# A change to a kernel

A Trainium2 kernel in raw Bass for eight cores. Each change is traced through the code before it is run; then its result is given, and at the end why.

## The inputs

From the reference program:

~~~python
kernel_name = 'mk_sandwich_d1_jaxref_1024_65b3a4'
def setup_inputs(seed: int = 0):
    np.random.seed(seed)
    _w = jnp.asarray
    def _L0_attn_setup():
        import jax, jax.numpy as jnp
        import numpy as np
        B, L, D = (32, 2048, 1024)
        key = jax.random.key(seed)
        ks = jax.random.split(key, 6)
        x = jax.random.normal(ks[0], (B, L, D), dtype=jnp.float32)
        lam0 = jax.random.uniform(ks[1], (D,), minval=0.7, maxval=0.9, dtype=jnp.float32)
        lambda_log = jnp.log(lam0)
        gamma = jnp.ones((D,), dtype=jnp.float32)
        scale = 1.0 / np.sqrt(D)
        W_in = jax.random.normal(ks[2], (D, D), dtype=jnp.float32) * scale
        b_in = jnp.zeros((D,), dtype=jnp.float32)
        W_out = jax.random.normal(ks[3], (D, D), dtype=jnp.float32) * scale
        b_out = jnp.zeros((D,), dtype=jnp.float32)
        return {'x': x, 'lambda_log': lambda_log, 'gamma': gamma, 'W_in': W_in, 'b_in': b_in, 'W_out': W_out, 'b_out': b_out}
    _L0_attn_in = _L0_attn_setup()
    def _L0_ffn_setup():
        import jax, jax.numpy as jnp
        import numpy as np
        EMBED_DIM = 1024
        HIDDEN = 4 * EMBED_DIM
        BATCH, SEQ = (4, 4096)
        EPS = 1e-05
        def _quant_weight(w):
            s = jnp.clip(jnp.mean(jnp.abs(w)), EPS, None)
            wq = jnp.clip(jnp.round(w / s), -1.0, 1.0) * s
            return w + jax.lax.stop_gradient(wq - w)
        def _quant_act(x):
            scale = 127.0 / jnp.clip(jnp.max(jnp.abs(x), axis=-1, keepdims=True), EPS, None)
            xq = jnp.clip(jnp.round(x * scale), -128.0, 127.0) / scale
            return x + jax.lax.stop_gradient(xq - x)
        def _bitlinear(x, w):
            return jnp.einsum('bsi,oi->bso', _quant_act(x), _quant_weight(w))
        key = jax.random.key(seed)
        k1, k2, k3 = jax.random.split(key, 3)
        x = jax.random.normal(k1, (BATCH, SEQ, EMBED_DIM), dtype=jnp.float32)
        w1 = jax.random.normal(k2, (HIDDEN, EMBED_DIM), dtype=jnp.float32) * (1.0 / np.sqrt(EMBED_DIM))
        w2 = jax.random.normal(k3, (EMBED_DIM, HIDDEN), dtype=jnp.float32) * (1.0 / np.sqrt(HIDDEN))
        return {'x': x, 'w1': w1, 'w2': w2}
    _L0_ffn_in = _L0_ffn_setup()
    _d = {
        "L0_attn_x": _L0_attn_in["x"],
        "L0_attn_lambda_log": _L0_attn_in["lambda_log"],
        "L0_attn_gamma": _L0_attn_in["gamma"],
        "L0_attn_W_in": _L0_attn_in["W_in"],
        "L0_attn_b_in": _L0_attn_in["b_in"],
        "L0_attn_W_out": _L0_attn_in["W_out"],
        "L0_attn_b_out": _L0_attn_in["b_out"],
        "L0_ffn_w1": _L0_ffn_in["w1"],
        "L0_ffn_w2": _L0_ffn_in["w2"],
    }
    _x0 = _d["L0_attn_x"]
    _d["L0_attn_x"] = jax.random.normal(jax.random.fold_in(jax.random.key(seed), 1), (32, 2048, 1024), dtype=_x0.dtype)
    del _x0
    return _d
~~~

## The kernel

This version passes the check below. Parts that the changes do not touch are left out, as marked.

~~~python
import contextlib
import numpy as np
import concourse.bass as bass
import concourse.mybir as mybir
from concourse.bass_utils import run_bass_kernel_spmd
F32 = mybir.dt.float32
F32R = mybir.dt.float32r
BF16 = mybir.dt.bfloat16
F16 = mybir.dt.float16
FP8 = mybir.dt.float8e4
ALU = mybir.AluOpType
AF = mybir.ActivationFunctionType
AX = mybir.AxisListType
NCORES = 8
EPS = 1e-5
MAGIC = 1536.0
def build_program(NB=4, L=2048, D=1024, H=4096):
    R = NB * L
    NT = R // 128
    TA = 512
    NBLK = R // TA
    TPB = TA // 128
    SEGB = L // TA
    DT = D // 128
    HT = H // 128
    NCH = D * H // (128 * 1024)
    nc = bass.Bass("TRN2", target_bir_lowering=False)
    x_d = nc.dram_tensor("x", [R, D], F32, kind="ExternalInput").ap()
    win_d = nc.dram_tensor("winT", [128, DT * D], F32, kind="ExternalInput").ap()
    wout_d = nc.dram_tensor("woutT", [128, DT * D], F32, kind="ExternalInput").ap()
    vec_d = nc.dram_tensor("vecs", [128, 3 * DT], F32, kind="ExternalInput").ap()
    bout_d = nc.dram_tensor("b_out", [128, D], F32, kind="ExternalInput").ap()
    w1_d = nc.dram_tensor("w1T", [128, DT * H], F32, kind="ExternalInput").ap()
    w2_d = nc.dram_tensor("w2T", [128, HT * D], F32, kind="ExternalInput").ap()
    id_d = nc.dram_tensor("ident", [128, 128], F32, kind="ExternalInput").ap()
    y_d = nc.dram_tensor("y", [R, D], F32, kind="ExternalOutput").ap()
    ao_d = nc.dram_tensor("aoscr", [R, D], F32, kind="Internal").ap()
    ABS2, TERN1, TERN2 = (16, 44), (18, 44), (44, 63)
    def spread(c, span):
        return span[0] + (c * (span[1] - span[0])) // NCH
    def abs_chunks(t):
        return [c for c in range(2 * NCH)
                if (c // 2 if c < NCH else spread(c - NCH, ABS2)) == t]
    def tern_chunks(t):
        return [q for q in range(2 * NCH)
                if spread(q % NCH, TERN1 if q < NCH else TERN2) == t]
    NS1, NS2 = 8, 3
    loads = []
    for t in range(TERN2[0]):
        loads += [("abs", a) for a in abs_chunks(t)]
        loads += [("tern", q) for q in tern_chunks(t)]
    load_no = {what: n for n, what in enumerate(loads)}
    SUMB = (4, 11)
    es = contextlib.ExitStack()
    with es:
        def sb(name, shape, dt, stack=es):
            return stack.enter_context(nc.sbuf_tensor(name, shape, dt))
        def ps(name, shape, stack):
            return stack.enter_context(nc.psum_tensor(name, shape, F32))
        def S(name):
            return es.enter_context(nc.semaphore(name))
# ... lines 62 to 107 left out
        with contextlib.ExitStack() as st:
            wi_stg = sb("wi_stg", [128, DT * D], F32, st)
            stg = [sb(f"stg{i}", [128, 1024], F32, st) for i in range(NS1)]
        w1q = sb("w1q", [128, DT * H], FP8)
        w2q = sb("w2q", [128, HT * D], FP8)
        with contextlib.ExitStack() as pa:
            xr = [sb(f"xr{i}", [128, D], F32, pa) for i in range(4)]
            wst = [sb(f"wst{i}", [128, 1024], F32, pa) for i in range(3)]
            lnT = sb("lnT", [128, DT * TA], F32R, pa)
# ... lines 117 to 119 left out
            gu = [sb(f"gu{i}", [128, TA], F32, pa) for i in range(2)]
            ao = [sb(f"ao{i}", [128, D], F32, pa) for i in range(2)]
            pst = [ps(f"pst{i}", [128, 512], pa) for i in range(2)]
            psu = [ps(f"psu{i}", [128, TA], pa) for i in range(2)]
            psa = [ps(f"psa{i}", [128, D], pa) for i in range(2)]
        xb = [None, None]
        ab = [None, None]
        lb = [None, None]
        r2 = [None] * 6
        xb[0] = sb("xb0", [128, D], F32)
        ab[0] = sb("ab0", [128, D], F32)
        lb[0] = sb("lb0", [128, D], F32)
        cb = sb("cb", [128, D], F32)
        y16 = sb("y16", [128, H], F16)
        r2[5] = sb("r2_5", [128, D], F32)
        xb[1] = sb("xb1", [128, D], F32)
        ab[1] = sb("ab1", [128, D], F32)
        lb[1] = sb("lb1", [128, D], F32)
        for i in range(5):
            r2[i] = sb(f"r2_{i}", [128, D], F32)
        qdT = [sb(f"qdT{i}", [128, D], BF16) for i in range(2)]
        qd = [sb(f"qd{i}", [128, D], BF16) for i in range(2)]
        q16 = sb("q16", [128, D], F16)
        pad1 = sb("pad1", [128, 1536], F32)
        hb = sb("hb", [128, H], F32)
        qh = sb("qh", [128, H], BF16)
        qhT = [sb(f"qhT{i}", [128, H], BF16) for i in range(2)]
        t4 = [sb(f"t4_{i}", [128, D], F32) for i in range(2)]
        psh = [ps(f"psh{i}", [128, 1024], es) for i in range(3)]
        psf = ps("psf", [128, D], es)
        lnT3 = lnT[:].rearrange("p (k t) -> p k t", k=DT)
        yT3 = yT[:].rearrange("p (k t) -> p k t", k=DT)
        winT4 = winT[:].rearrange("p (k j m) -> p k j m", k=DT, j=DT)
        woutT3 = woutT[:].rearrange("p (k d) -> p k d", k=DT)
        w1q3 = w1q[:].rearrange("p (j h) -> p j h", j=DT)
        w2q3 = w2q[:].rearrange("p (i d) -> p i d", i=HT)
        qdT3 = [q[:].rearrange("p (j t) -> p j t", j=DT) for q in qdT]
        qhT3 = [q[:].rearrange("p (i t) -> p i t", i=HT) for q in qhT]
        vec_ld = S("vec_ld")
        id_ld = S("id_ld")
        bout_ld = S("bout_ld")
        wi_ld = [S(f"wi_ld{k}") for k in range(DT)]
        wo_ld = [S(f"wo_ld{k}") for k in range(DT)]
        x_ld = [S(f"x_ld{i}") for i in range(4)]
        stg_ld = [S(f"stg_ld{i}") for i in range(NS1)]
        wst_ld = [S(f"wst_ld{i}") for i in range(NS2)]
        ao_st = [S(f"ao_st{i}") for i in range(2)]
        xb_ld = [S(f"xb_ld{i}") for i in range(2)]
        ab_ld = [S(f"ab_ld{i}") for i in range(2)]
        qdT_ld = [S(f"qdT_ld{i}") for i in range(2)]
        qhT_ld = [[S(f"qhT_ld{i}{h}") for h in range(2)] for i in range(2)]
        y_st = [S(f"y_st{i}") for i in range(2)]
        s_cst = S("s_cst")
        s_lam = S("s_lam")
        s_gb = S("s_gb")
# ... lines 175 to 184 left out
        s_gu = S("s_gu")
        s_y = S("s_y")
        s_a = S("s_a")
        s_ao = S("s_ao")
        s_abs = S("s_abs")
        s_red = S("s_red")
# ... lines 191 to 221 left out
        blk = es.enter_context(nc.Block())
        def rows(t):
            return slice(128 * t, 128 * (t + 1))
        @blk.gpsimd
        def _(g):
            pm = 0
            g.memset(ones[:], 1.0)
            g.memset(magic[:], MAGIC)
            g.memset(zerov[:], 0.0)
            g.memset(mxh[:], EPS)
            g.memset(mhalf[:], -0.5).then_inc(s_cst)
            for t in range(4):
                g.dma_start(xr[t][:], x_d[rows(t), :]).then_inc(x_ld[t], 16)
            g.wait_ge(s_cst, 1)
            def stats1(t):
                nonlocal pm
                g.wait_ge(s_st1, t + 1)
                i = t % 4
                g.tensor_scalar(ve1[:, i:i + 1], mv1[:, 2 * i + 1:2 * i + 2], EPS, None,
                                op0=ALU.add).then_inc(s_pm)
                pm += 1
                g.wait_ge(s_pm, pm)
                g.tensor_tensor(rstd1[:, t:t + 1], ve1[:, i:i + 1], mhalf[:],
                                op=ALU.pow).then_inc(s_pm)
                pm += 1
                g.wait_ge(s_pm, pm)
                g.tensor_scalar(nb1[:, t:t + 1], mv1[:, 2 * i:2 * i + 1],
                                rstd1[:, t:t + 1], -1.0, op0=ALU.mult,
                                op1=ALU.mult).then_inc(s_rs1)
            def load_x(t):
                g.wait_ge(s_tp, 2 * (t - 3))
                g.dma_start(xr[t % 4][:], x_d[rows(t), :]).then_inc(x_ld[t % 4], 16)
            def store_ao(t):
                g.wait_ge(s_ao, t + 1)
                g.dma_start(ao_d[rows(t), :], ao[t % 2][:]).then_inc(ao_st[t % 2], 16)
            for t in range(TPB):
                stats1(t)
            for t in range(TPB):
                load_x(TPB + t)
            stats1(TPB)
            stats1(TPB + 1)
            for b in range(NBLK - 1):
                n1 = TPB * (b + 1)
                n2 = TPB * (b + 2)
                stats1(n1 + 2)
                stats1(n1 + 3)
                if b + 2 < NBLK:
                    load_x(n2)
                    load_x(n2 + 1)
                    load_x(n2 + 2)
                store_ao(TPB * b)
                if b + 2 < NBLK:
                    load_x(n2 + 3)
                store_ao(TPB * b + 1)
                if b + 2 < NBLK:
                    stats1(n2)
                store_ao(TPB * b + 2)
                if b + 2 < NBLK:
                    stats1(n2 + 1)
                store_ao(TPB * b + 3)
            def stats2(t):
                nonlocal pm
                i = t % 2
                g.wait_ge(s_st2, t + 1)
                g.tensor_scalar(ve2[:, i:i + 1], mv2[:, 2 * i + 1:2 * i + 2], EPS, None,
                                op0=ALU.add).then_inc(s_pm)
                pm += 1
                g.wait_ge(s_pm, pm)
                if t >= 2:
                    g.wait_ge(s_t2, t - 1)
                g.tensor_tensor(rstd2[:, i:i + 1], ve2[:, i:i + 1], mhalf[:],
                                op=ALU.pow).then_inc(s_pm)
                pm += 1
                g.wait_ge(s_pm, pm)
                g.tensor_scalar(nb2[:, i:i + 1], mv2[:, 2 * i:2 * i + 1],
                                rstd2[:, i:i + 1], -1.0, op0=ALU.mult,
                                op1=ALU.mult).then_inc(s_rs2)
            def stats3(t):
                nonlocal pm
                i = t % 2
                g.wait_ge(s_st3, t + 1)
                g.tensor_scalar(ve3[:, i:i + 1], mv3[:, 2 * i + 1:2 * i + 2], EPS, None,
                                op0=ALU.add).then_inc(s_pm)
                pm += 1
                g.wait_ge(s_pm, pm)
                if t >= 2:
                    g.wait_ge(s_m3, 4 * (t - 1))
                g.tensor_tensor(rstd3[:, i:i + 1], ve3[:, i:i + 1], mhalf[:], op=ALU.pow)
                if t >= 2:
                    g.wait_ge(s_c, t - 1)
                g.tensor_scalar(nm3[:, i:i + 1], mv3[:, 2 * i:2 * i + 1], -1.0, None,
                                op0=ALU.mult).then_inc(s_rs3)
# ... lines 314 to 338 left out
            def load_xa(t):
                if t >= 2:
                    g.wait_ge(s_r2, t - 1)
                elif t == 0:
                    g.wait_ge(s_tp, 2 * NT)
                else:
                    g.wait_ge(s_u, DT * NBLK)
                g.wait_ge(ao_st[t % 2], 16 * (t // 2 + 1))
                g.dma_start(xb[t % 2][:], x_d[rows(t), :]).then_inc(xb_ld[t % 2], 16)
                g.dma_start(ab[t % 2][:], ao_d[rows(t), :]).then_inc(ab_ld[t % 2], 16)
            def store_y(t):
                g.wait_ge(s_out, t + 1)
                g.dma_start(y_d[rows(t), :], t4[t % 2][:]).then_inc(y_st[t % 2], 16)
            load_xa(0)
            stats2(0)
            load_xa(1)
            store_ao(NT - 4)
            stats3(0)
            store_ao(NT - 3)
            load_xa(2)
            stats2(1)
            store_ao(NT - 2)
            stats3(1)
            store_ao(NT - 1)
            for s in range(NT + 3):
                if s + 3 < NT:
                    load_xa(s + 3)
                if 0 <= s - 3:
                    statsf(s - 3)
                    store_y(s - 3)
                if s + 2 < NT:
                    stats2(s + 2)
                    stats3(s + 2)
            g.wait_ge(y_st[0], 16 * (NT // 2))
            g.wait_ge(y_st[1], 16 * (NT // 2))
        @blk.sync
        def _(s):
            for k in range(DT):
                s.dma_start(wi_stg[:, 1024 * k:1024 * (k + 1)],
                            win_d[:, 1024 * k:1024 * (k + 1)]).then_inc(wi_ld[k], 16)
            for k in range(DT):
                s.dma_start(stg[k][:], wout_d[:, 1024 * k:1024 * (k + 1)]
                            ).then_inc(wo_ld[k], 16)
            for n, (what, c) in enumerate(loads):
                if n < NS1:
                    s.wait_ge(s_woc, n + 1)
                elif loads[n - NS1][0] == "abs":
                    s.wait_ge(s_abs, loads[n - NS1][1] + 1)
                else:
                    s.wait_ge(s_tern, loads[n - NS1][1] + 1)
                src = w1_d if c < NCH else w2_d
                cc = c % NCH
                s.dma_start(stg[n % NS1][:], src[:, 1024 * cc:1024 * (cc + 1)]
                            ).then_inc(stg_ld[n % NS1], 16)
            for c in range(NCH):
                if c >= NS2:
                    s.wait_ge(s_tern, NCH + c - NS2 + 1)
                s.dma_start(wst[c % NS2][:], w2_d[:, 1024 * c:1024 * (c + 1)]
                            ).then_inc(wst_ld[c % NS2], 16)
            def transpose_qd(t):
                s.wait_ge(s_qd, t + 1)
                if t >= 2:
                    s.wait_ge(s_h, 4 * (t - 1))
                s.dma_start_transpose(qdT3[t % 2], qd[t % 2][:]
                                      ).then_inc(qdT_ld[t % 2], 16)
            def transpose_qh(t):
                for hf in range(2):
                    s.wait_ge(s_qh, 2 * t + hf + 1)
                    if t >= 2:
                        s.wait_ge(s_f, t - 1)
                    s.dma_start_transpose(
                        qhT3[t % 2][:, 16 * hf:16 * (hf + 1), :],
                        qh[:, 2048 * hf:2048 * (hf + 1)]
                    ).then_inc(qhT_ld[t % 2][hf], 16)
            transpose_qd(0)
            for sl in range(NT + 1):
                if sl >= 1:
                    transpose_qh(sl - 1)
                if sl + 1 < NT:
                    transpose_qd(sl + 1)
        @blk.tensor
        def _(t):
            def transposes(ta):
                t.wait_ge(s_ln1, ta + 1)
                for hf in range(2):
                    grp = 2 * ta + hf
                    if grp >= 2:
                        t.wait_ge(s_lte, grp - 1)
                    mm = None
                    for r in range(4):
                        k = 4 * hf + r
                        mm = t.transpose(pst[hf][:, 128 * r:128 * (r + 1)],
                                         xr[ta % 4][:, 128 * k:128 * (k + 1)], ident[:])
                    mm.then_inc(s_tp)
            def w_out(b, tt):
                ta = TPB * b + tt
                if ta >= 2:
                    t.wait_ge(s_ao, ta - 1)
                mm = None
                for k in range(DT):
                    for hf in range(2):
                        mm = t.matmul(psa[ta % 2][:, 512 * hf:512 * (hf + 1)],
                                      yT3[:, k, 128 * tt:128 * (tt + 1)],
                                      woutT3[:, k, 512 * hf:512 * (hf + 1)],
                                      start=(k == 0), stop=(k == DT - 1))
                mm.then_inc(s_a)
            t.wait_ge(id_ld, 16)
            for tt in range(TPB):
                transposes(tt)
            for b in range(NBLK):
                t.wait_ge(s_lte, 2 * TPB * (b + 1))
                for k in range(DT):
# ... lines 451 to 455 left out
                    mm = None
                    for j in range(DT):
                        mm = t.matmul(psu[c % 2][:], winT4[:, k, j, :], lnT3[:, j, :],
                                      start=(j == 0), stop=(j == DT - 1))
                    mm.then_inc(s_u)
                if b in SUMB:
                    w = SUMB.index(b)
                    t.wait_ge(s_red, w + 1)
                    t.matmul(pst[0][:, 0:1], ones[:], rsum[:, w:w + 1],
                             start=True, stop=True).then_inc(s_sum)
                    t.wait_ge(s_sc, w + 1)
                if b + 1 < NBLK:
                    transposes(TPB * (b + 1))
                    transposes(TPB * (b + 1) + 1)
                if b == 0:
                    t.wait_ge(s_woc, DT)
                t.wait_ge(s_y, DT * (b + 1))
                w_out(b, 0)
                if b + 1 < NBLK:
                    transposes(TPB * (b + 1) + 2)
                w_out(b, 1)
                if b + 1 < NBLK:
                    transposes(TPB * (b + 1) + 3)
                w_out(b, 2)
                w_out(b, 3)
            def ffn1(ta):
                t.wait_ge(qdT_ld[ta % 2], 16 * (ta // 2 + 1))
                for c in range(4):
                    q = 4 * ta + c
                    if q >= 3:
                        t.wait_ge(s_gel, q - 2)
                    if q == 2:
                        t.wait_ge(s_ao, NT)
                    mm = None
                    for j in range(DT):
                        for hf in range(2):
                            mm = t.matmul(
                                psh[q % 3][:, 512 * hf:512 * (hf + 1)], qdT3[ta % 2][:, j, :],
                                w1q3[:, j, 1024 * c + 512 * hf:1024 * c + 512 * (hf + 1)],
                                start=(j == 0), stop=(j == DT - 1))
                    mm.then_inc(s_h)
# ... lines 497 to 510 left out
                mm.then_inc(s_f)
            t.wait_ge(s_tern, 2 * NCH)
            for s in range(NT + 2):
                if s < NT:
                    ffn1(s)
                if s >= 2:
                    ffn2(s - 2)
        @blk.vector
        def _(v):
            def stats1(t):
                o = 12 * (t % 2)
                v.wait_ge(x_ld[t % 4], 16 * (t // 4 + 1))
                if t >= 2:
                    v.wait_ge(s_st1, t - 1)
                v.bn_stats(bn1[:, o:o + 6], xr[t % 4][:, 0:512])
                v.bn_stats(bn1[:, o + 6:o + 12], xr[t % 4][:, 512:1024]).then_inc(s_bn1)
                v.wait_ge(s_bn1, t + 1)
                if t >= 4:
                    v.wait_ge(s_rs1, t - 3)
                i = t % 4
                v.bn_aggr(mv1[:, 2 * i:2 * i + 2], bn1[:, o:o + 12]).then_inc(s_st1)
            def scan(b, k):
                c = DT * b + k
                v.wait_ge(s_gu, c + 1)
                if b >= 1:
                    v.wait_ge(s_y, c - DT + 1)
                init = 0.0 if b % SEGB == 0 else yT3[:, k, TA - 1:TA]
                v.tensor_tensor_scan(yT3[:, k, :], lamx[:, k:k + 1].to_broadcast([128, TA]),
                                     gu[c % 2][:], init, op0=ALU.mult,
                                     op1=ALU.add).then_inc(s_y)
            def ternary(q):
                v.wait_ge(s_thr, q // NCH + 1)
                if q < NCH:
                    n = load_no["tern", q]
                    src = stg[n % NS1]
                    dst = w1q[:, 1024 * q:1024 * (q + 1)]
                    v.wait_ge(stg_ld[n % NS1], 16 * (n // NS1 + 1))
                else:
                    c = q - NCH
                    src = wst[c % NS2]
                    dst = w2q[:, 1024 * c:1024 * (c + 1)]
                    v.wait_ge(wst_ld[c % NS2], 16 * (c // NS2 + 1))
                i = q // NCH
                v.tensor_scalar(dst, src[:], thr[:, i:i + 1], None, op0=ALU.is_gt,
                                saturate=False).then_inc(s_gt)
                v.wait_ge(s_gt, q + 1)
                v.scalar_tensor_tensor(dst, src[:], nthr[:, i:i + 1], dst, op0=ALU.is_lt,
                                       op1=ALU.subtract, reverse1=True,
                                       saturate=False).then_inc(s_tern)
            v.wait_ge(vec_ld, 16)
            v.tensor_tensor(gbv[:], vecs[:, DT:2 * DT], vecs[:, 2 * DT:3 * DT],
                            op=ALU.mult).then_inc(s_gb)
            v.wait_ge(s_lam, 1)
            for t in range(TPB):
                stats1(t)
            for k in range(DT):
                v.wait_ge(wi_ld[k], 16)
                v.tensor_copy(winT[:, 1024 * k:1024 * (k + 1)],
                              wi_stg[:, 1024 * k:1024 * (k + 1)]).then_inc(s_wic)
            stats1(TPB)
            stats1(TPB + 1)
            for b in range(NBLK - 1):
                n1 = TPB * (b + 1)
                n2 = TPB * (b + 2)
                if b in SUMB:
                    i = SUMB.index(b)
                    v.wait_ge(s_abs, NCH * (i + 1))
                    v.tensor_reduce(rsum[:, i:i + 1], racc[:, NCH * i:NCH * (i + 1)],
                                    axis=AX.X, op=ALU.add).then_inc(s_red)
                scan(b, 0)
                scan(b, 1)
                stats1(n1 + 2)
                scan(b, 2)
                scan(b, 3)
                stats1(n1 + 3)
                for k in range(4, DT):
                    scan(b, k)
                if b in SUMB:
                    i = SUMB.index(b)
                    v.wait_ge(s_sum, i + 1)
                    v.tensor_scalar(sw[:, i:i + 1], pst[0][:, 0:1], 1.0 / (D * H), EPS,
                                    op0=ALU.mult, op1=ALU.max).then_inc(s_sc)
                    v.wait_ge(s_sc, i + 1)
                    v.tensor_scalar(thr[:, i:i + 1], sw[:, i:i + 1], 0.5, None,
                                    op0=ALU.mult)
                    v.tensor_scalar(nthr[:, i:i + 1], sw[:, i:i + 1], -0.5, None,
                                    op0=ALU.mult).then_inc(s_thr)
                for tt in range(TPB):
                    for q in tern_chunks(TPB * b + tt):
                        if q == 0:
                            v.wait_ge(s_wic, DT)
                        if q == NCH:
                            v.wait_ge(s_abs, 2 * NCH)
                            v.wait_ge(s_tern, NCH)
                        ternary(q)
                if b + 2 < NBLK:
                    stats1(n2)
                    stats1(n2 + 1)
            def residual(t):
                i = t % 2
                o = 12 * i
                v.wait_ge(ab_ld[i], 16 * (t // 2 + 1))
                v.tensor_tensor(ab[i][:], ab[i][:], bout[:], op=ALU.add).then_inc(s_ab)
                v.wait_ge(s_ab, t + 1)
                v.wait_ge(s_l1b, t + 1)
                v.tensor_tensor(ab[i][:], ab[i][:], lb[i][:], op=ALU.add).then_inc(s_at)
                v.wait_ge(s_at, t + 1)
                v.bn_stats(bn2[:, o:o + 6], ab[i][:, 0:512])
                v.bn_stats(bn2[:, o + 6:o + 12], ab[i][:, 512:1024]).then_inc(s_bn2)
                v.wait_ge(s_bn2, t + 1)
                if t >= 2:
                    v.wait_ge(s_rs2, t - 1)
                v.bn_aggr(mv2[:, 2 * i:2 * i + 2], bn2[:, o:o + 12]).then_inc(s_st2)
            def r2_of(t):
                i = t % 2
                o = 12 * i
                v.wait_ge(s_t2, t + 1)
                if t >= 6:
                    v.wait_ge(s_out, t - 5)
                v.tensor_tensor(r2[t % 6][:], lb[i][:], xb[i][:], op=ALU.add).then_inc(s_r2)
                v.wait_ge(s_r2, t + 1)
                v.bn_stats(bn3[:, o:o + 6], r2[t % 6][:, 0:512])
                v.bn_stats(bn3[:, o + 6:o + 12], r2[t % 6][:, 512:1024]).then_inc(s_bn3)
                v.wait_ge(s_bn3, t + 1)
                if t >= 2:
                    v.wait_ge(s_rs3, t - 1)
                v.bn_aggr(mv3[:, 2 * i:2 * i + 2], bn3[:, o:o + 12]).then_inc(s_st3)
            def scale3(t):
                i = t % 2
                v.wait_ge(s_c, t + 1)
                v.tensor_reduce(mx3[:, i:i + 1], cb[:], axis=AX.X, op=ALU.max,
                                apply_absolute_value=True).then_inc(s_m3)
                v.wait_ge(s_m3, 4 * t + 1)
                v.tensor_scalar(cl3[:, i:i + 1], mx3[:, i:i + 1], rstd3[:, i:i + 1], EPS,
                                op0=ALU.mult, op1=ALU.max).then_inc(s_m3)
                v.wait_ge(s_m3, 4 * t + 2)
                v.tensor_scalar(g3[:, t % 4:t % 4 + 1], cl3[:, i:i + 1], sw[:, 0:1],
                                1.0 / 127.0, op0=ALU.mult, op1=ALU.mult)
                v.reciprocal(iv3[:, i:i + 1], cl3[:, i:i + 1]).then_inc(s_m3)
                v.wait_ge(s_m3, 4 * t + 3)
                v.tensor_scalar(a3[:, i:i + 1], iv3[:, i:i + 1], 127.0, rstd3[:, i:i + 1],
                                op0=ALU.mult, op1=ALU.mult).then_inc(s_m3)
            def quant3(t):
                v.wait_ge(s_q16, t + 1)
                if t >= 2:
                    v.wait_ge(qdT_ld[t % 2], 16 * (t // 2))
                v.tensor_scalar(qd[t % 2][:], q16[:], -MAGIC, None,
                                op0=ALU.add).then_inc(s_qd)
            def max_h(t, c):
                v.wait_ge(s_gel, 4 * t + c + 1)
                if c == 0 and t >= 1:
                    v.wait_ge(s_mh, 8 * t)
                v.tensor_reduce(mxh[:, c:c + 1], hb[:, 1024 * c:1024 * (c + 1)], axis=AX.X,
                                op=ALU.max, apply_absolute_value=True).then_inc(s_mh)
# ... lines 665 to 679 left out
            def quant4(t, hf):
                v.wait_ge(s_y16, 2 * t + hf + 1)
                if t >= 1:
                    v.wait_ge(qhT_ld[(t - 1) % 2][hf], 16 * ((t - 1) // 2 + 1))
                sl = slice(2048 * hf, 2048 * (hf + 1))
                v.tensor_scalar(qh[:, sl], y16[:, sl], -MAGIC, None,
                                op0=ALU.add).then_inc(s_qh)
            def stats_f(t):
                i = t % 2
                o = 12 * i
                v.wait_ge(s_f, t + 1)
                v.bn_stats(bnf[:, o:o + 6], psf[:, 0:512])
                v.bn_stats(bnf[:, o + 6:o + 12], psf[:, 512:1024]).then_inc(s_bnf)
                v.wait_ge(s_bnf, t + 1)
                if t >= 2:
                    v.wait_ge(s_rsf, t - 1)
                v.bn_aggr(mvf[:, 2 * i:2 * i + 2], bnf[:, o:o + 12]).then_inc(s_stf)
            def out(t):
                v.wait_ge(s_t4, t + 1)
                v.tensor_tensor(t4[t % 2][:], t4[t % 2][:], r2[t % 6][:],
                                op=ALU.add).then_inc(s_out)
            v.wait_ge(bout_ld, 16)
            v.wait_ge(s_cst, 1)
            scan(NBLK - 1, 0)
            scan(NBLK - 1, 1)
            scan(NBLK - 1, 2)
            residual(0)
            for k in range(3, DT):
                scan(NBLK - 1, k)
            r2_of(0)
            for tt in range(TPB):
                for q in tern_chunks(NT - TPB + tt):
                    ternary(q)
            scale3(0)
            residual(1)
            quant3(0)
            r2_of(1)
            for s in range(NT + 3):
                if s >= 3:
                    stats_f(s - 3)
                if s + 1 < NT:
                    scale3(s + 1)
                if s < NT:
                    max_h(s, 0)
                if s >= 3:
                    out(s - 3)
                if s + 1 < NT:
                    quant3(s + 1)
                if s < NT:
                    max_h(s, 1)
                if s + 2 < NT:
                    residual(s + 2)
                if s < NT:
                    max_h(s, 2)
                    max_h(s, 3)
                    scale4(s)
                if s + 2 < NT:
                    r2_of(s + 2)
                if s < NT:
                    quant4(s, 0)
                    quant4(s, 1)
        @blk.scalar
        def _(a):
            a.dma_start(ident[:], id_d).then_inc(id_ld, 16)
            a.dma_start(vecs[:], vec_d).then_inc(vec_ld, 16)
            a.dma_start(bout[:], bout_d).then_inc(bout_ld, 16)
            a.wait_ge(s_cst, 1)
            a.wait_ge(vec_ld, 16)
            a.activation(lamx[:], vecs[:, 0:DT], AF.Exp, bias=zerov[:],
                         scale=1.0).then_inc(s_lam)
            def ln1(t):
                a.wait_ge(s_rs1, t + 1)
                a.activation(xr[t % 4][:], xr[t % 4][:], AF.Identity, bias=nb1[:, t:t + 1],
                             scale=rstd1[:, t:t + 1]).then_inc(s_ln1)
            def evac(t):
                tt = t % TPB
                for hf in range(2):
                    a.wait_ge(s_tp, 2 * t + hf + 1)
                    a.activation(
                        lnT3[:, 4 * hf:4 * hf + 4, 128 * tt:128 * (tt + 1)],
                        pst[hf][:].rearrange("p (q r) -> p q r", q=4),
                        AF.Identity, bias=zerov[:], scale=1.0).then_inc(s_lte)
            def gamma_u(b, k):
                c = DT * b + k
                a.wait_ge(s_u, c + 1)
                if c >= 2:
                    a.wait_ge(s_y, c - 1)
                a.activation(gu[c % 2][:], psu[c % 2][:], AF.Identity, bias=gbv[:, k:k + 1],
                             scale=vecs[:, DT + k:DT + k + 1]).then_inc(s_gu)
            def abs_sum(c):
                n = load_no["abs", c]
                a.wait_ge(stg_ld[n % NS1], 16 * (n // NS1 + 1))
                a.activation(stg[n % NS1][:], stg[n % NS1][:], AF.Abs, bias=zerov[:],
                             scale=1.0, accum_out=racc[:, c:c + 1]).then_inc(s_abs)
            def attn_out(t):
                a.wait_ge(s_a, t + 1)
                if t >= 2:
                    a.wait_ge(ao_st[t % 2], 16 * (t // 2))
                a.activation(ao[t % 2][:], psa[t % 2][:], AF.Identity, bias=zerov[:],
                             scale=1.0).then_inc(s_ao)
            def w_out_copy(k):
                a.wait_ge(wo_ld[k], 16)
                a.activation(woutT[:, 1024 * k:1024 * (k + 1)],
                             stg[k][:], AF.Identity, bias=zerov[:], scale=1.0).then_inc(s_woc)
            for t in range(TPB):
                ln1(t)
                evac(t)
            a.wait_ge(s_gb, 1)
            for b in range(NBLK - 1):
                n1 = TPB * (b + 1)
                ch = [c for tt in range(TPB) for c in abs_chunks(TPB * b + tt)]
                half = len(ch) // 2
                gamma_u(b, 0)
                gamma_u(b, 1)
                ln1(n1)
                gamma_u(b, 2)
                ln1(n1 + 1)
                gamma_u(b, 3)
                gamma_u(b, 4)
                if b == 0:
                    for k in range(DT):
                        w_out_copy(k)
                ln1(n1 + 2)
                gamma_u(b, 5)
                for c in ch[:half]:
                    abs_sum(c)
                gamma_u(b, 6)
                ln1(n1 + 3)
                gamma_u(b, 7)
                evac(n1)
                evac(n1 + 1)
                for c in ch[half:half + 2]:
                    abs_sum(c)
                attn_out(n1 - 4)
                evac(n1 + 2)
                for c in ch[half + 2:half + 3]:
                    abs_sum(c)
                attn_out(n1 - 3)
                evac(n1 + 3)
                for c in ch[half + 3:]:
                    abs_sum(c)
                attn_out(n1 - 2)
                attn_out(n1 - 1)
            def ln1_again(t):
                a.wait_ge(xb_ld[t % 2], 16 * (t // 2 + 1))
                if t >= 2:
                    a.wait_ge(s_r2, t - 1)
                a.activation(lb[t % 2][:], xb[t % 2][:], AF.Identity, bias=nb1[:, t:t + 1],
                             scale=rstd1[:, t:t + 1]).then_inc(s_l1b)
            def ln2(t):
                i = t % 2
                a.wait_ge(s_rs2, t + 1)
                a.activation(lb[i][:], ab[i][:], AF.Identity, bias=nb2[:, i:i + 1],
                             scale=rstd2[:, i:i + 1]).then_inc(s_t2)
            def centre(t):
                i = t % 2
                a.wait_ge(s_rs3, t + 1)
                if t >= 1:
                    a.wait_ge(s_q16, t)
                a.activation(cb[:], r2[t % 6][:], AF.Identity, bias=nm3[:, i:i + 1],
                             scale=1.0).then_inc(s_c)
            def round3(t):
                a.wait_ge(s_m3, 4 * t + 4)
                if t >= 1:
                    a.wait_ge(s_qd, t)
                a.activation(q16[:], cb[:], AF.Identity, bias=magic[:],
                             scale=a3[:, t % 2:t % 2 + 1]).then_inc(s_q16)
            def gelu(t, c):
                q = 4 * t + c
                a.wait_ge(s_h, q + 1)
                if t >= 1 and c == 0:
                    a.wait_ge(s_y16, 2 * t)
                a.activation(hb[:, 1024 * c:1024 * (c + 1)], psh[q % 3][:], AF.Gelu,
                             bias=zerov[:], scale=g3[:, t % 4:t % 4 + 1]).then_inc(s_gel)
            def round4(t, hf):
                sl = slice(2048 * hf, 2048 * (hf + 1))
                a.wait_ge(s_mh, 8 * t + 7)
                if t >= 1:
                    a.wait_ge(s_qh, 2 * (t - 1) + hf + 1)
                a.activation(y16[:, sl], hb[:, sl], AF.Identity, bias=magic[:],
                             scale=a4[:, t % 2:t % 2 + 1]).then_inc(s_y16)
            def ln4(t):
                i = t % 2
                a.wait_ge(s_rsf, t + 1)
                if t >= 2:
                    a.wait_ge(y_st[i], 16 * (t // 2))
                a.activation(t4[i][:], psf[:], AF.Identity, bias=B4[:, i:i + 1],
                             scale=A4[:, i:i + 1]).then_inc(s_t4)
            gamma_u(NBLK - 1, 0)
            gamma_u(NBLK - 1, 1)
            ln1_again(0)
            for k in range(2, 6):
                gamma_u(NBLK - 1, k)
            ln2(0)
            gamma_u(NBLK - 1, 6)
            gamma_u(NBLK - 1, 7)
            attn_out(NT - 4)
            centre(0)
            ln1_again(1)
            attn_out(NT - 3)
            round3(0)
            ln2(1)
            attn_out(NT - 2)
            attn_out(NT - 1)
            for s in range(NT + 3):
                if s + 1 < NT:
                    centre(s + 1)
                if s < NT:
                    gelu(s, 0)
                if s >= 3:
                    ln4(s - 3)
                if s + 1 < NT:
                    round3(s + 1)
                if s < NT:
                    gelu(s, 1)
                if s + 2 < NT:
# ... lines 896 to 905 left out
_NC_CACHE = {}
def kernel(L0_attn_x, L0_attn_lambda_log, L0_attn_gamma, L0_attn_W_in,
# ... lines 908 to 914 left out
    DT, HT = Df // 128, Hf // 128
# ... lines 916 to 919 left out
    def vec(a):
        return np.asarray(a, dtype=np.float32).reshape(DT, 128).T
# ... lines 922 to 951 left out
~~~

## The check

Each version is built for the chip and then run in the instruction-level simulator with its race detector on. The run must end, and the outputs must be finite and agree with the reference within bounds. A version can fail by a data race, a semaphore race, a deadlock, NaN or inf, wrong values, a read of memory that it has not written, or a refusal by the build. The simulator fills memory that was never written with NaN and refuses most reads of bytes that still belong to an earlier tile. The race detector takes semaphore waits and drains, with what follows from them, as order. Queue order serves between TensorE's matmuls and transposes, except in the row-tile case below; on another engine it does not order a compute instruction's write after an earlier compute instruction's read, whatever the distance. It also counts as data races, when nothing orders them, two engines on one PSUM bank and 32-partition quadrant, reads included; two matmuls from different row tiles of one tiling mode into one bank and quadrant; and two Pool instructions in which different Q7 cores both read or both write the same 16 partitions, the cores being counted from each operand's start partition. A wait on an engine's compute instruction covers its earlier compute instructions. Most reads of SBUF or PSUM bytes last written under another tensor's name are refused, padding included.

## Change 1, to the kernel above

~~~diff
--- before.py
+++ after.py
@@ -35,7 +35,7 @@
     id_d = nc.dram_tensor("ident", [128, 128], F32, kind="ExternalInput").ap()
     y_d = nc.dram_tensor("y", [R, D], F32, kind="ExternalOutput").ap()
     ao_d = nc.dram_tensor("aoscr", [R, D], F32, kind="Internal").ap()
-    ABS2, TERN1, TERN2 = (16, 44), (18, 44), (44, 63)
+    ABS2, TERN1, TERN2 = (16, 44), (18, 44), (44, 60)
     def spread(c, span):
         return span[0] + (c * (span[1] - span[0])) // NCH
     def abs_chunks(t):
@@ -45,6 +45,7 @@
         return [q for q in range(2 * NCH)
                 if spread(q % NCH, TERN1 if q < NCH else TERN2) == t]
     NS1, NS2 = 8, 3
+    FLIGHT = 3
     loads = []
     for t in range(TERN2[0]):
         loads += [("abs", a) for a in abs_chunks(t)]
@@ -131,11 +132,11 @@
         lb[0] = sb("lb0", [128, D], F32)
         cb = sb("cb", [128, D], F32)
         y16 = sb("y16", [128, H], F16)
-        r2[5] = sb("r2_5", [128, D], F32)
+        r2[0] = sb("r2_0", [128, D], F32)
         xb[1] = sb("xb1", [128, D], F32)
         ab[1] = sb("ab1", [128, D], F32)
         lb[1] = sb("lb1", [128, D], F32)
-        for i in range(5):
+        for i in range(1, 6):
             r2[i] = sb(f"r2_{i}", [128, D], F32)
         qdT = [sb(f"qdT{i}", [128, D], BF16) for i in range(2)]
         qd = [sb(f"qd{i}", [128, D], BF16) for i in range(2)]
@@ -160,6 +161,7 @@
         bout_ld = S("bout_ld")
         wi_ld = [S(f"wi_ld{k}") for k in range(DT)]
         wo_ld = [S(f"wo_ld{k}") for k in range(DT)]
+        x0_ld = [S(f"x0_ld{i}") for i in range(4)]
         x_ld = [S(f"x_ld{i}") for i in range(4)]
         stg_ld = [S(f"stg_ld{i}") for i in range(NS1)]
         wst_ld = [S(f"wst_ld{i}") for i in range(NS2)]
@@ -230,8 +232,6 @@
             g.memset(zerov[:], 0.0)
             g.memset(mxh[:], EPS)
             g.memset(mhalf[:], -0.5).then_inc(s_cst)
-            for t in range(4):
-                g.dma_start(xr[t][:], x_d[rows(t), :]).then_inc(x_ld[t], 16)
             g.wait_ge(s_cst, 1)
             def stats1(t):
                 nonlocal pm
@@ -251,34 +251,21 @@
             def load_x(t):
                 g.wait_ge(s_tp, 2 * (t - 3))
                 g.dma_start(xr[t % 4][:], x_d[rows(t), :]).then_inc(x_ld[t % 4], 16)
-            def store_ao(t):
-                g.wait_ge(s_ao, t + 1)
-                g.dma_start(ao_d[rows(t), :], ao[t % 2][:]).then_inc(ao_st[t % 2], 16)
             for t in range(TPB):
                 stats1(t)
             for t in range(TPB):
                 load_x(TPB + t)
             stats1(TPB)
-            stats1(TPB + 1)
             for b in range(NBLK - 1):
                 n1 = TPB * (b + 1)
                 n2 = TPB * (b + 2)
+                stats1(n1 + 1)
                 stats1(n1 + 2)
                 stats1(n1 + 3)
                 if b + 2 < NBLK:
-                    load_x(n2)
-                    load_x(n2 + 1)
-                    load_x(n2 + 2)
-                store_ao(TPB * b)
-                if b + 2 < NBLK:
-                    load_x(n2 + 3)
-                store_ao(TPB * b + 1)
-                if b + 2 < NBLK:
+                    for tt in range(TPB):
+                        load_x(n2 + tt)
                     stats1(n2)
-                store_ao(TPB * b + 2)
-                if b + 2 < NBLK:
-                    stats1(n2 + 1)
-                store_ao(TPB * b + 3)
             def stats2(t):
                 nonlocal pm
                 i = t % 2
@@ -351,15 +338,11 @@
                 g.dma_start(y_d[rows(t), :], t4[t % 2][:]).then_inc(y_st[t % 2], 16)
             load_xa(0)
             stats2(0)
+            stats3(0)
             load_xa(1)
-            store_ao(NT - 4)
-            stats3(0)
-            store_ao(NT - 3)
+            stats2(1)
             load_xa(2)
-            stats2(1)
-            store_ao(NT - 2)
             stats3(1)
-            store_ao(NT - 1)
             for s in range(NT + 3):
                 if s + 3 < NT:
                     load_xa(s + 3)
@@ -373,7 +356,9 @@
             g.wait_ge(y_st[1], 16 * (NT // 2))
         @blk.sync
         def _(s):
-            for k in range(DT):
+            for t in range(0, TPB, 2):
+                s.dma_start(xr[t][:], x_d[rows(t), :]).then_inc(x0_ld[t], 16)
+            for k in range(0, DT, 2):
                 s.dma_start(wi_stg[:, 1024 * k:1024 * (k + 1)],
                             win_d[:, 1024 * k:1024 * (k + 1)]).then_inc(wi_ld[k], 16)
             for k in range(DT):
@@ -386,6 +371,9 @@
                     s.wait_ge(s_abs, loads[n - NS1][1] + 1)
                 else:
                     s.wait_ge(s_tern, loads[n - NS1][1] + 1)
+                if n >= FLIGHT:
+                    m = n - FLIGHT
+                    s.wait_ge(stg_ld[m % NS1], 16 * (m // NS1 + 1))
                 src = w1_d if c < NCH else w2_d
                 cc = c % NCH
                 s.dma_start(stg[n % NS1][:], src[:, 1024 * cc:1024 * (cc + 1)]
@@ -436,6 +424,8 @@
                     t.wait_ge(s_ao, ta - 1)
                 mm = None
                 for k in range(DT):
+                    if tt == 0:
+                        t.wait_ge(s_y, DT * b + k + 1)
                     for hf in range(2):
                         mm = t.matmul(psa[ta % 2][:, 512 * hf:512 * (hf + 1)],
                                       yT3[:, k, 128 * tt:128 * (tt + 1)],
@@ -464,20 +454,12 @@
                     t.matmul(pst[0][:, 0:1], ones[:], rsum[:, w:w + 1],
                              start=True, stop=True).then_inc(s_sum)
                     t.wait_ge(s_sc, w + 1)
-                if b + 1 < NBLK:
-                    transposes(TPB * (b + 1))
-                    transposes(TPB * (b + 1) + 1)
                 if b == 0:
                     t.wait_ge(s_woc, DT)
-                t.wait_ge(s_y, DT * (b + 1))
-                w_out(b, 0)
-                if b + 1 < NBLK:
-                    transposes(TPB * (b + 1) + 2)
-                w_out(b, 1)
-                if b + 1 < NBLK:
-                    transposes(TPB * (b + 1) + 3)
-                w_out(b, 2)
-                w_out(b, 3)
+                for tt in range(TPB):
+                    if b + 1 < NBLK:
+                        transposes(TPB * (b + 1) + tt)
+                    w_out(b, tt)
             def ffn1(ta):
                 t.wait_ge(qdT_ld[ta % 2], 16 * (ta // 2 + 1))
                 for c in range(4):
@@ -519,7 +501,10 @@
         def _(v):
             def stats1(t):
                 o = 12 * (t % 2)
-                v.wait_ge(x_ld[t % 4], 16 * (t // 4 + 1))
+                if t < 4:
+                    v.wait_ge(x0_ld[t], 16)
+                else:
+                    v.wait_ge(x_ld[t % 4], 16 * (t // 4))
                 if t >= 2:
                     v.wait_ge(s_st1, t - 1)
                 v.bn_stats(bn1[:, o:o + 6], xr[t % 4][:, 0:512])
@@ -568,7 +553,6 @@
                 v.tensor_copy(winT[:, 1024 * k:1024 * (k + 1)],
                               wi_stg[:, 1024 * k:1024 * (k + 1)]).then_inc(s_wic)
             stats1(TPB)
-            stats1(TPB + 1)
             for b in range(NBLK - 1):
                 n1 = TPB * (b + 1)
                 n2 = TPB * (b + 2)
@@ -578,13 +562,14 @@
                     v.tensor_reduce(rsum[:, i:i + 1], racc[:, NCH * i:NCH * (i + 1)],
                                     axis=AX.X, op=ALU.add).then_inc(s_red)
                 scan(b, 0)
+                stats1(n1 + 1)
                 scan(b, 1)
-                stats1(n1 + 2)
                 scan(b, 2)
                 scan(b, 3)
-                stats1(n1 + 3)
+                stats1(n1 + 2)
                 for k in range(4, DT):
                     scan(b, k)
+                stats1(n1 + 3)
                 if b in SUMB:
                     i = SUMB.index(b)
                     v.wait_ge(s_sum, i + 1)
@@ -605,7 +590,6 @@
                         ternary(q)
                 if b + 2 < NBLK:
                     stats1(n2)
-                    stats1(n2 + 1)
             def residual(t):
                 i = t % 2
                 o = 12 * i
@@ -704,15 +688,15 @@
             scan(NBLK - 1, 1)
             scan(NBLK - 1, 2)
             residual(0)
-            for k in range(3, DT):
-                scan(NBLK - 1, k)
+            scan(NBLK - 1, 3)
+            scan(NBLK - 1, 4)
+            scan(NBLK - 1, 5)
             r2_of(0)
-            for tt in range(TPB):
-                for q in tern_chunks(NT - TPB + tt):
-                    ternary(q)
+            scan(NBLK - 1, 6)
+            scan(NBLK - 1, 7)
             scale3(0)
+            quant3(0)
             residual(1)
-            quant3(0)
             r2_of(1)
             for s in range(NT + 3):
                 if s >= 3:
@@ -740,8 +724,13 @@
                     quant4(s, 1)
         @blk.scalar
         def _(a):
+            for t in range(1, TPB, 2):
+                a.dma_start(xr[t][:], x_d[rows(t), :]).then_inc(x0_ld[t], 16)
             a.dma_start(ident[:], id_d).then_inc(id_ld, 16)
             a.dma_start(vecs[:], vec_d).then_inc(vec_ld, 16)
+            for k in range(1, DT, 2):
+                a.dma_start(wi_stg[:, 1024 * k:1024 * (k + 1)],
+                            win_d[:, 1024 * k:1024 * (k + 1)]).then_inc(wi_ld[k], 16)
             a.dma_start(bout[:], bout_d).then_inc(bout_ld, 16)
             a.wait_ge(s_cst, 1)
             a.wait_ge(vec_ld, 16)
@@ -777,6 +766,9 @@
                     a.wait_ge(ao_st[t % 2], 16 * (t // 2))
                 a.activation(ao[t % 2][:], psa[t % 2][:], AF.Identity, bias=zerov[:],
                              scale=1.0).then_inc(s_ao)
+            def store_ao(t):
+                a.wait_ge(s_ao, t + 1)
+                a.dma_start(ao_d[rows(t), :], ao[t % 2][:]).then_inc(ao_st[t % 2], 16)
             def w_out_copy(k):
                 a.wait_ge(wo_ld[k], 16)
                 a.activation(woutT[:, 1024 * k:1024 * (k + 1)],
@@ -791,34 +783,39 @@
                 half = len(ch) // 2
                 gamma_u(b, 0)
                 gamma_u(b, 1)
-                ln1(n1)
-                gamma_u(b, 2)
+                if b >= 1:
+                    store_ao(n1 - 5)
+                for k in range(2, DT - 1):
+                    gamma_u(b, k)
+                    for c in ch[k - 2:k - 1] if k < 2 + half else ():
+                        abs_sum(c)
+                    if b == 0:
+                        w_out_copy(k - 2)
+                    if k == 5:
+                        ln1(n1)
+                gamma_u(b, DT - 1)
+                if b == 0:
+                    for k in range(5, DT):
+                        w_out_copy(k)
+                evac(n1)
                 ln1(n1 + 1)
-                gamma_u(b, 3)
-                gamma_u(b, 4)
-                if b == 0:
-                    for k in range(DT):
-                        w_out_copy(k)
-                ln1(n1 + 2)
-                gamma_u(b, 5)
-                for c in ch[:half]:
-                    abs_sum(c)
-                gamma_u(b, 6)
-                ln1(n1 + 3)
-                gamma_u(b, 7)
-                evac(n1)
-                evac(n1 + 1)
+                attn_out(n1 - 4)
                 for c in ch[half:half + 2]:
                     abs_sum(c)
-                attn_out(n1 - 4)
-                evac(n1 + 2)
+                store_ao(n1 - 4)
+                evac(n1 + 1)
+                ln1(n1 + 2)
+                attn_out(n1 - 3)
                 for c in ch[half + 2:half + 3]:
                     abs_sum(c)
-                attn_out(n1 - 3)
-                evac(n1 + 3)
+                store_ao(n1 - 3)
+                evac(n1 + 2)
+                ln1(n1 + 3)
+                attn_out(n1 - 2)
                 for c in ch[half + 3:]:
                     abs_sum(c)
-                attn_out(n1 - 2)
+                store_ao(n1 - 2)
+                evac(n1 + 3)
                 attn_out(n1 - 1)
             def ln1_again(t):
                 a.wait_ge(xb_ld[t % 2], 16 * (t // 2 + 1))
@@ -867,20 +864,25 @@
                              scale=A4[:, i:i + 1]).then_inc(s_t4)
             gamma_u(NBLK - 1, 0)
             gamma_u(NBLK - 1, 1)
+            store_ao(NT - 5)
             ln1_again(0)
-            for k in range(2, 6):
+            for k in range(2, 5):
                 gamma_u(NBLK - 1, k)
             ln2(0)
-            gamma_u(NBLK - 1, 6)
-            gamma_u(NBLK - 1, 7)
+            for k in range(5, 8):
+                gamma_u(NBLK - 1, k)
+            centre(0)
             attn_out(NT - 4)
-            centre(0)
+            round3(0)
+            store_ao(NT - 4)
             ln1_again(1)
             attn_out(NT - 3)
-            round3(0)
             ln2(1)
+            store_ao(NT - 3)
             attn_out(NT - 2)
+            store_ao(NT - 2)
             attn_out(NT - 1)
+            store_ao(NT - 1)
             for s in range(NT + 3):
                 if s + 1 < NT:
                     centre(s + 1)
~~~

### Trace

1. Hunks in order.
- `TERN2` end 63→60: times of ternary q 32..63.
- `FLIGHT = 3`: new constant.
- `r2[0]` is allocated after `y16`, and `r2[1..5]` after `lb[1]`: overlay addresses.
- `x0_ld[0..3]`: four new semaphores for the first x tiles.
- GpSimd: first x loads and all `store_ao` removed; stats1/load_x reordered.
- GpSimd tail: load_xa, stats2, stats3 reordered.
- Sync: even xr tiles and even wi_stg chunks; a wait on `stg_ld` of load n-3.
- Tensor: `s_y` wait per k in `w_out` for tt == 0; transposes and w_out alternate.
- Vector: stats1 waits and positions; the tail loses its ternary block and is reordered.
- Scalar: odd xr and wi_stg DMAs, `store_ao`, and a new order of gamma_u, abs_sum, w_out_copy, ln1, evac, attn_out; new tail order.

2. TERN2. NB=4 gives R=8192, NT=64, NBLK=16, TPB=4, NCH=32. `spread` gives 44 + c*16//32, so c=31 lands on 59. The vector loop runs b=0..14, t=0..59. Does removing the block for t=60..63 lose a ternary? No: `tern_chunks(60..63)` is empty, and `s_tern` still reaches 64.

3. r2 placement. Printed sizes in pa: xr 16 KiB, wst 12 KiB, lnT 16 KiB. Laid over these: xb0, ab0, lb0, cb on xr; y16 on wst0 and wst1; `r2[0]` on wst2; xb1, ab1, lb1 and `r2[1]` on lnT. Could `r2_of(0)` overwrite wst2 while a ternary reads it? The last reader of wst2 is c=29, before `residual(0)` on Vector. `residual(0)` increments `s_st2`; stats2(0) waits on it and gives `s_rs2`; ln2(0) gives `s_t2`; `r2_of(0)` waits `v.wait_ge(s_t2, t + 1)`. That chain covers the ternary. For `r2[1]`, `r2_of(1)` needs `s_t2` ≥ 2 from ln2(1), which follows gamma_u(15,7) and its `s_u` ≥ 128, so the lnT reads are over. Lines 117 to 119, which name the tensors after lnT, are left out. The slots of r2[2..5] are now first written by a later r2_of than before.

4. First x loads. xr[0], xr[2] go from Sync, xr[1], xr[3] from Scalar, each with its own `x0_ld[t]`. Vector waits `x0_ld[t]` ≥ 16 for t<4. For t=4..7 `x_ld` has had one load, and the wait is 16*(t//4)=16; for t=63 it is 240, the fifteenth load. Counts agree. `load_x(4)` waits `s_tp` ≥ 2, after transposes(0).

5. wi_stg: even chunks on Sync and odd ones on Scalar, each with `wi_ld[k]`; Vector waits on each `wi_ld[k]`. The sources and destinations are disjoint.

6. FLIGHT. Load n waits `stg_ld[m % 8]` ≥ 16*(m//8+1) with m=n-3. Load m+8 is later than n, so no other load on that semaphore is in flight. The Trainium skill's DMA page warns that two DMAs in flight on one semaphore can satisfy a wait early; here each slot has one at a time.

7. store_ao on Scalar. `attn_out(t)` waits `ao_st[t%2]` ≥ 16*(t//2) before rewriting ao. `store_ao(t)` waits `s_ao` ≥ t+1. The stores come n1-5 (for b≥1), n1-4, n1-3, n1-2 per block, then NT-5 to NT-1 in the tail: all 64. attn_out(n1-2) precedes store_ao(n1-2), and store n1-4 was issued earlier, so its wait can be met.

8. Tensor order. transposes(n1) follows all u matmuls of block b, so evac(n1) cannot overwrite lnT early. transposes(n1+1) needs `s_lte` ≥ 2*n1+1, from evac(n1), which Scalar issues before attn_out(n1-4). The k=7 wait in w_out(b,0) is `s_y` ≥ 8*(b+1), the old total. The sum matmul into pst[0] comes after `s_lte` ≥ 8*(b+1) and before the transposes. Lines 451 to 455 are left out, so the psu wait is not shown.

9. Scalar, b=0, by hand. n1=4. `abs_chunks(t)` gives chunks 2t and 2t+1, so ch=[0..7] and half=4. gamma_u(0,0) and gamma_u(0,1) run; `store_ao` is skipped. At k=2: gamma_u(0,2); `ch[0:1]`=[0] since 2<6, so `abs_sum(0)`; then `w_out_copy(0)`.

10. What does `abs_sum(0)` wait for? `n = load_no["abs", c]` is 0, because `loads` begins with ("abs", 0). So Scalar executes `a.wait_ge(stg_ld[n % NS1], 16 * (n // NS1 + 1))`, that is stg_ld[0] ≥ 16.

11. Who increments `stg_ld[0]`? Only the Sync loop over `loads`. Its first trip, n=0, takes `if n < NS1: s.wait_ge(s_woc, n + 1)`, that is s_woc ≥ 1. The earlier wout loads into stg[k] increment `wo_ld[k]`, not `stg_ld`, so they cannot satisfy step 10.

12. Who increments `s_woc`? Among the printed lines only `w_out_copy`, whose first call is `w_out_copy(k - 2)` at k=2, after the `abs_sum` call in the same loop body. Could Scalar run it first? The Trainium skill's TensorE page calls the ScalarE queue strict FIFO, and a wait on that engine holds what is behind it. Before the loop Scalar issues only DMAs, lamx, ln1 and evac, and no copy.

13. So Scalar waits for stg_ld[0], which needs Sync's load 0, which waits for s_woc ≥ 1, which Scalar would give only after that wait. Previously all eight `w_out_copy` calls stood before the first `abs_sum`; the new interleaving reverses the pair. No timing changes this, as each wait is on a value with no other source.

14. Does anything break earlier? Up to k=2 of b=0, the actions are the loads of steps 4 and 5, four ln1/evac pairs, winT copies and the first u matmuls and scans, each ordered by its own waits. gamma_u(0,2) waits `s_y` ≥ 1 from scan(0,0), which Vector places before `stats1(n1 + 1)`. GpSimd's stats1(5) is likewise served by load_x(5). So Scalar does reach abs_sum(0).

15. Remaining places, briefly. In b≥1 the first-half abs_sum chunks sit early in the block's loads: in b=5, loads 37 and 38 need releases of abs 32 and 34, done in b=4. The tail's round3(0) follows gamma_u(15,7), so q16 and the later PSUM reuse follow `s_u` 128; `if q == 2: t.wait_ge(s_ao, NT)` still guards psa. ffn2, statsf and scale4 are partly left out and are not needed.

16. Weighing: one fault is certain on every schedule, the Scalar–Sync cycle at b=0, k=2, between `abs_sum(0)` and `w_out_copy(0)`. No race or space fault was found ahead of it. The run should stop with Scalar on stg_ld[0] and Sync on s_woc, and Tensor soon held at `t.wait_ge(s_woc, DT)` or by gu. The forecast is a deadlock.

Verdict before the run: it deadlocks (chance of passing: 2 in 100).

### Result

The version deadlocked.

~~~text
DeadlockException: Deadlock detected!
simulate(): machine quiescent with 5 timeline(s) still parked — deadlock:
  Core 0: ACT waits for SP, SP waits for ACT.
  Core 0: ACT is stuck at I-20565 (EventSemaphore, just before kernel.py:761): stg_ld0 (Sem127) is 0 and must be >= 16. SP I-2551 (DMACopy, kernel.py:379) would add 16, but comes 1 instruction after I-2550, where SP is stuck; 11 more instructions would add to it.
  Core 0: SP is stuck at I-2550 (EventSemaphore, just before kernel.py:379): s_woc (Sem156) is 0 and must be >= 1. ACT I-20568 (Activation, kernel.py:774) would add 1, but comes 3 instructions after I-20565, where ACT is stuck; 7 more instructions would add to it.
  Core 0: DVE is stuck at I-15331 (EventSemaphore, just before kernel.py:523): s_gu (Sem165) is 3 and must be >= 4. ACT I-20571 (Activation, kernel.py:756) would add 1, but comes 6 instructions after I-20565, where ACT is stuck; 124 more instructions would add to it.
  Core 0: PL is stuck at I-96 (EventSemaphore, just before kernel.py:240): s_st1 (Sem158) is 6 and must be >= 7. DVE I-15339 (BNStatsAggregate, kernel.py:516) would add 1, but comes 8 instructions after I-15331, where DVE is stuck; 57 more instructions would add to it.
  Core 0: PE is stuck at I-3561 (EventSemaphore, just before kernel.py:448): s_gu (Sem165) is 3 and must be >= 4. ACT I-20571 (Activation, kernel.py:756) would add 1, but comes 6 instructions after I-20565, where ACT is stuck; 124 more instructions would add to it.
~~~

## Trying a fix

Step 13 found this cycle: ACT at `abs_sum(0)` holds `stg_ld0` at 0 of 16, and SP before load 0 holds `s_woc` at 0 of 1. `w_out_copy(k - 2)` must precede `abs_sum(c)`; at k=3, 4 and 5 the same slip recurs, and one swap mends all four.

~~~diff
--- before.py
+++ after.py
@@ -788,8 +788,8 @@
                 for k in range(2, DT - 1):
                     gamma_u(b, k)
+                    if b == 0:
+                        w_out_copy(k - 2)
                     for c in ch[k - 2:k - 1] if k < 2 + half else ():
                         abs_sum(c)
-                    if b == 0:
-                        w_out_copy(k - 2)
                     if k == 5:
                         ln1(n1)
~~~

For k=2 to 5, `w_out_copy(k - 2)` raises `s_woc` to k-1, which releases load k-2 for `abs_sum(k - 2)`. Copies 0 to 4 and then 5 to 7 still make eight, and no count or allocation moves. Blocks from b=1 on are unchanged; their loads need releases that precede them. The remaining risk is a fault in the reordered tail or in the overlays over left-out tensors, which the deadlock hid; none shows in the printed waits. Chance of passing: 90 in 100.

The patched version passed the check.

The run confirms that the swap ends the deadlock and that no fault hidden behind it fails the check; the patched version was not run on a chip. In the cycle named before the patch, the two verbs of holding are to be read as waiting: ACT waits for `stg_ld0` and so holds back `s_woc`, while SP waits for `s_woc` and so holds back `stg_ld0`. It cures the fault: the copy that frees a staging slot now precedes the wait for that slot's reload. The interleaving and the rest of the change stay. Putting all eight copies ahead of the `k` loop would also restore the order, but would give up their interleaving with `gamma_u`.

## Why change 1 failed

The rule comes from the code and the message: an engine does not pass its own unmet wait, so a call that makes an increment must not stand behind a wait that depends on it. Before the change, all eight `w_out_copy` calls at b = 0 stood ahead of the first `abs_sum`, which protected these lines. A chip would hang too: the hang page of the Trainium skill lists an unsatisfiable set of semaphore waits as a cause of kernel hangs.

The trace in hindsight. Steps 9 to 13 decided it, and they hold.

Step 15 is false in "loads 37 and 38 need releases of abs 32 and 34". In `loads`, number 37 is ("tern", 1), released by abs 29, and number 38 is ("abs", 36), released by abs 30. The chunks meant, abs 37 and abs 38, are loads 40 and 42, and these do wait for abs 32 and 34, done in b = 4.

Step 8 left the psu wait open because its lines are left out; the message shows PE parked on `s_gu`. Step 3 left the slots after lnT open for the same reason. The deadlocked run did not settle them; the patched version runs to the end with the same allocations, and the check reports no fault there.

To carry over. When calls are interleaved anew on one engine, check for each semaphore wait that now stands ahead of a call it used to follow, whether the wait moved earlier or the call later, whether the other engine's increment depends on a call now placed behind that wait; here a staging slot's reload depended on the copy that frees it.
